# A change to a kernel

A Trainium2 kernel in raw Bass for eight cores. Each change is traced through the code before it is run; then its result is given, and at the end why.

## The inputs

From the reference program:

~~~python
kernel_name = 'mk_seq_preln_d1_jaxref_2048_e87a02'
def setup_inputs(seed: int = 0):
    np.random.seed(seed)
    _w = jnp.asarray
    def _L0_attn_setup():
        import jax, jax.numpy as jnp
        import numpy as np
        H, DH, DR = (16, 128, 64)
        DN = DH - DR
        EPS = 1e-06
        def rmsnorm(x, w):
            return x * jax.lax.rsqrt(jnp.mean(x * x, axis=-1, keepdims=True) + EPS) * w
        def apply_rope(x, f):
            B, S, Hh, dr = x.shape
            xp = x.reshape(B, S, Hh, dr // 2, 2)
            x0, x1 = (xp[..., 0], xp[..., 1])
            cos, sin = (f[..., 0], f[..., 1])
            r0 = x0 * cos - x1 * sin
            r1 = x0 * sin + x1 * cos
            return jnp.stack([r0, r1], axis=-1).reshape(B, S, Hh, dr)
        key = jax.random.key(seed)
        ks = jax.random.split(key, 6)
        B, S, D, DL = (2, 2048, 2048, 512)
        x = jax.random.normal(ks[0], (B, S, D), jnp.float32)
        pos = jnp.arange(S, dtype=jnp.float32)[:, None]
        inv = 1.0 / 10000.0 ** (jnp.arange(0, DR, 2, dtype=jnp.float32) / DR)
        theta = pos * inv
        freqs = jnp.stack([jnp.cos(theta), jnp.sin(theta)], axis=-1)
        sc = lambda k, sh: jax.random.normal(k, sh, jnp.float32) * 0.02
        wq_w = sc(ks[1], (H * DH, D))
        wq_b = jnp.zeros((H * DH,), jnp.float32)
        wkv_a_w = sc(ks[2], (DL, D))
        wkv_b_w = sc(ks[3], (2 * H * DH, DL))
        norm_w = jnp.ones((DL,), jnp.float32)
        out_w = sc(ks[4], (D, H * DH))
        out_b = jnp.zeros((D,), jnp.float32)
        return dict(x=x, freqs=freqs, wq_w=wq_w, wq_b=wq_b, wkv_a_w=wkv_a_w, wkv_b_w=wkv_b_w, norm_w=norm_w, out_w=out_w, out_b=out_b)
    _L0_attn_in = _L0_attn_setup()
    def _L0_ffn_setup():
        import jax, jax.numpy as jnp
        import numpy as np
        B, S, H, I = (1, 64, 2048, 6144)
        def _quantized_matmul(x, w, scale):
            wq = w.astype(jnp.float8_e4m3fn).astype(x.dtype)
            y = jnp.einsum('bsi,io->bso', x, wq)
            return y * scale
        key = jax.random.key(seed)
        ks = jax.random.split(key, 7)
        return {'x': jax.random.normal(ks[0], (B, S, H), dtype=jnp.float32), 'gate_w': jax.random.normal(ks[1], (H, I), dtype=jnp.float32) * 0.02, 'up_w': jax.random.normal(ks[2], (H, I), dtype=jnp.float32) * 0.02, 'down_w': jax.random.normal(ks[3], (I, H), dtype=jnp.float32) * 0.02, 'gate_scale': jax.random.uniform(ks[4], (I,), dtype=jnp.float32, minval=0.5, maxval=1.5), 'up_scale': jax.random.uniform(ks[5], (I,), dtype=jnp.float32, minval=0.5, maxval=1.5), 'down_scale': jax.random.uniform(ks[6], (H,), dtype=jnp.float32, minval=0.5, maxval=1.5)}
    _L0_ffn_in = _L0_ffn_setup()
    _d = {
        "L0_attn_x": _L0_attn_in["x"],
        "L0_attn_freqs": _L0_attn_in["freqs"],
        "L0_attn_wq_w": _L0_attn_in["wq_w"],
        "L0_attn_wq_b": _L0_attn_in["wq_b"],
        "L0_attn_wkv_a_w": _L0_attn_in["wkv_a_w"],
        "L0_attn_wkv_b_w": _L0_attn_in["wkv_b_w"],
        "L0_attn_norm_w": _L0_attn_in["norm_w"],
        "L0_attn_out_w": _L0_attn_in["out_w"],
        "L0_attn_out_b": _L0_attn_in["out_b"],
        "L0_ffn_gate_w": _L0_ffn_in["gate_w"],
        "L0_ffn_up_w": _L0_ffn_in["up_w"],
        "L0_ffn_down_w": _L0_ffn_in["down_w"],
        "L0_ffn_gate_scale": _L0_ffn_in["gate_scale"],
        "L0_ffn_up_scale": _L0_ffn_in["up_scale"],
        "L0_ffn_down_scale": _L0_ffn_in["down_scale"],
    }
    _x0 = _d["L0_attn_x"]
    _d["L0_attn_x"] = jax.random.normal(jax.random.fold_in(jax.random.key(seed), 1), (4, 2048, 2048), dtype=_x0.dtype)
    del _x0
    return _d
~~~

## The kernel

This version passes the check below. Parts that the changes do not touch are left out, as marked.

~~~python
import numpy as np
import ml_dtypes
import contextlib
import concourse.bass as bass
import concourse.mybir as mybir
from concourse.bass_utils import run_bass_kernel_spmd
from concourse.alu_op_type import AluOpType as Op
F32 = mybir.dt.float32
BF16 = mybir.dt.bfloat16
FP8 = mybir.dt.float8e4
I32 = mybir.dt.int32
AFT = mybir.ActivationFunctionType
# ... lines 13 to 68 left out
def head_plan(h):
    steps = [[] for _ in range(12)]
    ends = [[] for _ in range(12)]
    def put(s, job, b, lo, n):
        steps[s].append((job, b, lo, n))
        if lo + n == UNITS[job[0]]:
            ends[s].append(job)
    n = h + 1
    at = 0
# ... lines 78 to 95 left out
    if h == 15:
        for s, d, lo, n in ([(s, 0, 2 * s, 2) for s in range(6)] + [(s, 1, 3 * s - 18, 3) for s in range(6, 10)]
                            + [(10, 0, 12, 3), (11, 1, 12, 3)]):
            put(s, ("P", 0, d), 7 - d, lo, n)
# ... lines 100 to 107 left out
KIND_COUNT = {
    "T": lambda n, half: 2 * n + half + 1,
# ... lines 110 to 119 left out
def build_nc():
# ... lines 121 to 142 left out
    A = bass.AP
    place = [16512]
    def at(name, cols, dt, offset):
        return nc.alloc_sbuf_tensor_at(name, [128, cols], dt, offset=offset)
# ... lines 147 to 149 left out
    o_xqt = take(32768)
# ... lines 151 to 154 left out
    o_vb1 = take(16640)
    o_kb = take(8192)
    o_wq = take(12288)
    o_wk = take(2048)
    o_wv = take(8192)
    o_ksq = take(4096)
# ... lines 161 to 163 left out
    o_qb = take(4096)
    o_bc = take(8192)
    o_cf = take(1024)
    o_cb = take(1024)
    o_small = take(2816)
    XQT = at("XQT", 16384, BF16, o_xqt)
    OT = at("OT", 16384, BF16, o_ot)
    LATT = at("LATT", 8192, BF16, o_latt)
    VB = [at("VBa", 8320, BF16, o_vb0), at("VBb", 8320, BF16, o_vb1)]
    KB = [at("KBa", 2048, BF16, o_kb), at("KBb", 2048, BF16, o_kb + 4096)]
    QB = [at("QBa", 1024, BF16, o_qb), at("QBb", 1024, BF16, o_qb + 2048)]
    WQ = [at(f"WQ{i}", 2048, BF16, o_wq + 4096 * i) for i in range(3)]
    WK = [at(f"WK{i}", 512, BF16, o_wk + 1024 * i) for i in range(2)]
    WV = [at(f"WV{i}", 2048, BF16, o_wv + 4096 * i) for i in range(2)]
    KSQ = at("KSQ", 2048, BF16, o_ksq)
    QSQ = at("QSQ", 1024, BF16, o_qsq)
    ON = [at("ONa", 512, BF16, o_on), at("ONb", 512, BF16, o_on + 1024)]
    P = [at(f"P{i}", 1024, BF16, o_p + 2048 * i) for i in range(4)]
    X = [at(f"X{i}", 2048, F32, o_ot + 8192 * i) for i in range(4)]
    XOT = [at("XOTa", 4096, BF16, o_wq + 4096), at("XOTb", 4096, BF16, o_vb0 + 8320)]
    XOTL = at("XOTL", 8192, BF16, o_vb1)
    WKVA = [at(f"WKVA{i}", 2048, BF16, o_wolo + 4096 * i) for i in range(4)]
    WST = [at(f"WST{i}", 2048, F32, (o_vb0, o_vb1)[i // 2] + 8192 * (i % 2)) for i in range(4)]
    LATU = [at("LATUa", 2048, F32, o_wolo + 16384), at("LATUb", 2048, F32, o_bc)]
    LSQ = at("LSQ", 2048, BF16, o_wolo + 24576)
    DIAG = at("DIAG", 512, F32, o_wolo + 28672)
    XH = [at(f"XH{i}", 2048, BF16, o_ksq + 4096 * i) for i in range(4)]
    WO = ([at(f"WO{i}", 2048, BF16, o_wolo + 4096 * i) for i in range(8)]
          + [at(f"WO{8 + i}", 2048, BF16, o_vb0 + 4096 * i) for i in range(4)]
          + [at(f"WO{12 + i}", 2048, BF16, (o_wv, o_wv + 4096, o_wq + 4096, o_wq + 8192)[i]) for i in range(4)])
    RES = [at("RES0", 2048, F32, o_latt), at("RES1", 2048, F32, o_latt + 8192), at("RES2", 2048, F32, o_kb),
           at("RES3", 2048, F32, o_ksq)]
# ... lines 196 to 212 stand in the diff
    SR = [at(f"SR{i}", 2048, BF16, o_vb1 + 8192 + 4096 * i) for i in range(2)]
    T24 = [at(f"T24{i}", 1024, BF16, o_vb1 + (24832 + 2048 * i if i < 4 else 20736 + 2048 * (i - 4))) for i in range(6)]
    T1R = [at(f"T1R{i}", 1024, BF16, o_vb1 + 33024 + 2048 * i) for i in range(2)]
    T3R = [at(f"T3R{i}", 1024, BF16, o_vb1 + 37120 + 2048 * i) for i in range(2)]
    MU = at("MU", 1024, F32, o_vb1 + 41216)
    RB = [at(f"RB{i}", 1024, F32, o_vb1 + 47360 + 4096 * i) for i in range(2)]
    OB = [at(f"OB{i}", 1024, F32, o_vb1 + 63744 + 4096 * i) for i in range(2)]
    OUT4 = [OB[0], OB[1], MU, M5C]
    DSC = [at(f"DSC{i}", 512, F32, o_vb1 + 71936 + 2048 * i) for i in range(2)]
    OUTB = at("OUTB", 2048, F32, o_bc)
    CF = at("CF", 256, F32, o_cf)
    CB = at("CB", 512, BF16, o_cb)
    IDF, WQB, NORMW, GSC, USC = CF[:, 0:128], CF[:, 128:144], CF[:, 144:148], CF[:, 148:196], CF[:, 196:244]
    IDB, ONES, MASK = CB[:, 0:128], CB[:, 128:256], A(CB, 256, [[512, 128], [128, 2], [1, 128]])
    so = [o_small]
    def small(name, cols, dt=F32):
        so[0] += 32 * (-(-cols * 4 // 32))
        return at(name, cols, dt, so[0] - 32 * (-(-cols * 4 // 32)))
    C2s = small("C2s", 16)
    M2s = small("M2s", 128)
    C2Q = small("C2Q", 16)
    WROPE = small("WROPE", 16)
    WQBG = small("WQBG", 16)
    EPSC = small("EPSC", 2)
    BNS = [small("BNSa", 24), small("BNSb", 24)]
    MV = small("MV", 48)
    SD = small("SD", 24)
    RSTD = small("RSTD", 24)
    VE = small("VE", 16)
    SHIFT = small("SHIFT", 16)
    MINUS = small("MINUS", 1)
    HALF = small("HALF", 1)
    NM = small("NM", 2, BF16)
    M2 = small("M2", 1)
    DG = small("DG", 2, BF16)
# ... lines 248 to 257 left out
    PS = es.enter_context(nc.psum_tensor("PS", [128, 4096], F32))
    def bank(i, lo=0, hi=512):
        return PS[:, i * 512 + lo:i * 512 + hi]
# ... lines 261 to 270 left out
    d_turn = [sem("d_turn0"), sem("d_turn1")]
# ... lines 272 to 277 left out
    d_spill = [sem(f"d_spill{i}") for i in range(4)]
# ... lines 279 to 286 left out
    v_xh = sem("v_xh")
# ... lines 288 to 304 left out
    v_tb = sem("v_tb")
    v_s2 = sem("v_s2")
    v_s4 = sem("v_s4")
# ... lines 308 to 313 left out
    g_s1 = sem("g_s1")
    g_s3 = sem("g_s3")
# ... lines 316 to 360 left out
    t_m3 = sem("t_m3")
    t_m4 = sem("t_m4")
    t_m5 = sem("t_m5")
    t_m6 = sem("t_m6")
    t_m7 = sem("t_m7")
# ... lines 366 to 375 left out
    order = [(("T", n, half), 6 + half) for n in range(12) for half in range(2)]
    order += first_plan()
    for h in range(16):
        for st in PLAN[h][0]:
            order += [(job, b) for job, b, lo, _ in st if lo == 0]
# ... lines 381 to 405 left out
        qb, j = (0, s) if s < 4 else (1, s - 4)
# ... lines 407 to 413 left out
    def p_ap(gs, lo, n):
        return A(P[gs % 4], lo, [[1024, 128], [512, 2], [1, n]])
    def out_bank(t, d):
        return (7, 6, 0, 1)[d] if t == 0 else (2 + d) % 4
    def ffn_bank(u, which):
        return ((4, 5, 6, 7), (2, 3, 0, 1))[u % 2]["abcd".index(which)]
    def a_raw(u, row, half):
        lo = 2048 * row + 1024 * half
        return W8[u % 4][:, lo:lo + 1024]
    def s_sum(u, k):
        return WS[u % 2][:, 1024 * (k - 1):1024 * k]
# ... lines 425 to 427 left out
    def raw(k, row, half):
        lo = 2048 * row + 1024 * half
        return RW[k][:, lo:lo + 1024]
    def a_block(k, row, qb):
        return A(FUSE, (8 * k + row) * 1024 + qb * 512, [[49152, 128], [2048, 4], [1, 512]])
    def s_block(t, lo=0):
        return A(t, lo, [[t.shape[1], 128], [512, 4], [1, 512]])
# ... lines 435 to 437 left out
    OUT_ORDER = ((1, 1), (0, 0), (0, 1), (1, 0))
    OUT_BANK = (None, BA, BB, BC)
    def out_place(dram, n, t0=0, nt=4):
        g, i = divmod(n, 4)
        qb, half = OUT_ORDER[i]
        return A(dram, (qb * 4 + t0) * 128 * 2048 + half * 1024 + g * 256, [[2048, 128], [128 * 2048, nt], [1, 256]])
    def four_tiles(t, lo=0, nt=4):
        return A(t, lo, [[1024, 128], [256, nt], [1, 256]])
    def bank_tiles(b, nt=4):
        return A(PS, b * 512, [[4096, 128], [256, nt], [1, 256]])
    def scale_of(n, nt=4):
        g, i = divmod(n, 4)
        return A(DSC[g % 2], OUT_ORDER[i][1] * 256, [[512, 128], [0, nt], [1, 256]])
    def sync_prog(e):
# ... lines 452 to 456 left out
        def turn_late(n):
            e.wait_ge(*normalised(n))
            e.dma_start_transpose(out=A(XOTL, (n - 12) * 128, [[8192, 128], [512, 16], [1, 128]]),
# ... lines 460 to 462 left out
        for half in range(2):
            e.dma_start(out=X[0][:, half * 1024:(half + 1) * 1024],
                        in_=xq_d.ap()[0:128, half * 1024:(half + 1) * 1024]).then_inc(d_first[half], 16)
# ... lines 466 to 493 left out
        e.dma_start(out=OUTB[:, :], in_=A(outb_d, 0, [[0, 128], [1, 2048]])).then_inc(d_outb, 16)
        def load_res(t):
            e.dma_start(out=RES[t % 4][:, :], in_=xq_d.ap()[t * 128:(t + 1) * 128, :]).then_inc(d_r[t % 4], 16)
        def turn_heads(h, qb):
            e.wait_ge(v_on, 4 * h + 2 * qb + 2)
            e.dma_start_transpose(out=A(OT, h * 1024 + qb * 512, [[16384, 128], [128, 4], [1, 128]]),
# ... lines 500 to 512 left out
        for qb in range(2):
            e.wait_ge(d_heads[qb], 256)
        load_res(3)
        for t in range(8):
            e.wait_ge(v_add, 4 * (t + 1))
            e.dma_start(out=res_d.ap()[t * 128:(t + 1) * 128, :], in_=RES[t % 4][:, :]).then_inc(d_spill[t % 4], 16)
            e.wait_ge(v_xh, 16 - len(NORM_ON_ACT) + t + 1)
            e.dma_start_transpose(out=A(X2T, t * 128, [[16384, 128], [1024, 16], [1, 128]]),
                                  in_=XH2[t % 2][:, :]).then_inc(d_turn[t % 2], 16)
            if t < 4:
                e.wait_ge(d_spill[t % 4], 16)
                load_res(t + 4)
        for i in range(4):
            e.wait_ge(d_spill[i], 32)
        e.wait_ge(t_m3, 48)
        e.wait_ge(v_fuse, 96)
        def load_scale(g):
            e.dma_start(out=A(DSC[g % 2], 0, [[512, 128], [256, 2], [1, 256]]),
                        in_=A(dsc_d, g * 256, [[0, 128], [1024, 2], [1, 256]])).then_inc(d_dsc[g % 2], 16)
# ... lines 532 to 550 left out
    def gpsimd_prog(e):
        def rstd(n):
            e.wait_ge(v_var, n + 1)
            e.tensor_tensor(VE[:, n:n + 1], MV[:, 2 * n + 1:2 * n + 2], EPSC[:, 0:1], Op.add).then_inc(g_ve, 1)
            e.wait_ge(g_ve, n + 1)
            e.tensor_tensor(RSTD[:, n:n + 1], VE[:, n:n + 1], HALF[:, 0:1], Op.pow).then_inc(g_rstd, 1)
            if n in NORM_ON_ACT:
                e.tensor_tensor(SHIFT[:, n:n + 1], MV[:, 2 * n:2 * n + 1], MINUS[:, 0:1], Op.mult).then_inc(g_minus, 1)
                e.wait_ge(g_rstd, n + 1)
                e.wait_ge(g_minus, normalised(n)[1])
                e.tensor_tensor(SHIFT[:, n:n + 1], SHIFT[:, n:n + 1], RSTD[:, n:n + 1], Op.mult).then_inc(g_shift, 1)
# ... lines 562 to 568 left out
        def load_wo(c0, c1):
            for c in range(c0, c1):
# ... lines 571 to 573 left out
        def first_sums(u):
            e.wait_ge(d_gu[u % 4], 16 * (u // 4 + 1))
            if u >= 2:
                e.wait_ge(t_m5, u - 1)
                e.wait_ge(v_s2, u - 1)
            e.tensor_tensor(s_sum(u, 1), a_raw(u, 1, 0), a_raw(u, 1, 1), Op.add).then_inc(g_s1, 1)
            if u >= 2:
                e.wait_ge(t_m7, u - 1)
            e.tensor_tensor(s_sum(u, 3), a_raw(u, 0, 0), a_raw(u, 1, 0), Op.subtract).then_inc(g_s3, 1)
        def load_top(g, k):
            e.dma_start(out=RW[k][:, 0:2048], in_=dn_d.ap()[g, :, k * 4096:k * 4096 + 2048]).then_inc(d_rp[k], 16)
        def load_low(g, k):
            e.dma_start(out=RW[k][:, 2048:4096],
# ... lines 587 to 598 left out
        rstd(8)
        rstd(9)
        rstd(10)
        rstd(11)
        rstd(12)
        rstd(13)
        rstd(14)
        rstd(15)
        for h in range(1, 16):
            if h == 1:
                e.wait_ge(t_lat, 12)
            elif h >= 3:
                e.wait_ge(t_q, count(("Q", h - 3, 1)))
            e.dma_start(out=WQ[h % 3][:, :], in_=wq_d.ap()[h, :, :]).then_inc(d_wq[h % 3], 16)
            if h >= 2:
                e.wait_ge(t_k, count(("K", h - 2, 3)))
            e.dma_start(out=WK[h % 2][:, :], in_=wk_d.ap()[h, :, :]).then_inc(d_wk[h % 2], 16)
            if h in (1, 3, 7):
                g = (0, 1, 3, 7).index(h)
                if g >= 2:
                    e.wait_ge(t_v, count(("V", g - 2, 15)))
                e.dma_start(out=WV[g % 2][:, :], in_=wv_d.ap()[g, :, :]).then_inc(d_wv[g % 2], 16)
            if 4 <= h < 8:
                load_wo(2 * (h - 4), 2 * (h - 4) + 2)
        e.wait_ge(t_v, count(("V", 3, 15)))
        for c in range(8, 16):
            if c >= 14:
                e.wait_ge(t_q, count(("Q", c - 1, 1)))
            e.wait_ge(t_av, 144 + 3 * (c - 8))
            load_wo(c, c + 1)
        e.wait_ge(t_av, 192)
        for u in range(2):
# ... lines 631 to 642 stand in the diff
            e.wait_ge(v_s4, u - 1)
            if u < 46:
                load_unit(u + 2)
            else:
                load_top(0, u - 46)
                load_low(0, u - 46)
        e.wait_ge(t_m4, 47)
        e.wait_ge(v_s4, 47)
# ... lines 651 to 662 stand in the diff
            for k in range(6):
                i = 6 * g + k + 1
                e.wait_ge(t_e1, i)
                e.wait_ge(v_e1, i)
                e.wait_ge(v_e3, i)
                load_top(g + 1, k)
            for k in range(6):
                i = 6 * g + k + 1
                e.wait_ge(t_e2, i)
                e.wait_ge(t_e3, i)
                e.wait_ge(v_e4, i)
                load_low(g + 1, k)
        for k in range(6):
            e.wait_ge(d_rp[k], 64)
            e.wait_ge(d_rq[k], 64)
    def vector_prog(e):
        nch = [0]
        def chain(ins):
            nch[0] += 1
            ins.then_inc(v_chain, 1)
            e.wait_ge(v_chain, nch[0])
        def stats(n):
            if n > 0:
                e.wait_ge(d_x[n % 4], x_count(n))
            for k in range(4):
                if n == 0 and k % 2 == 0:
                    e.wait_ge(d_first[k // 2], 16)
                ins = e.bn_stats(BNS[n % 2][:, 6 * k:6 * k + 6], X[n % 4][:, k * 512:(k + 1) * 512])
            chain(ins)
            e.bn_aggr(MV[:, 2 * n:2 * n + 2], BNS[n % 2][:, 0:24]).then_inc(v_var, 1)
        def normalise(n):
            e.wait_ge(g_rstd, n + 1)
            if n >= 4:
                e.wait_ge(t_t, count(("T", n - 4, 1)))
            e.tensor_scalar(XH[n % 4][:, :], X[n % 4][:, :], MV[:, 2 * n:2 * n + 1], RSTD[:, n:n + 1],
                            Op.subtract, Op.mult).then_inc(v_xh, 1)
        def diagonal(tb):
# ... lines 700 to 704 left out
            for i in range(4):
                ins = e.tensor_scalar(DIAG[:, i * 128:(i + 1) * 128], IDF, RSL[:, 4 * tb + i:4 * tb + i + 1], None,
                                      Op.mult)
            ins.then_inc(v_diag, 1)
        def latent(tb):
            e.wait_ge(t_bc, tb + 1)
            for dl in range(4):
                e.wait_ge(s_lat, 4 * tb + dl + 1)
                e.tensor_mul(LATT[:, dl * 2048 + tb * 512:dl * 2048 + tb * 512 + 512],
                             LATU[tb % 2][:, dl * 512:(dl + 1) * 512], bank(5)).then_inc(v_latt, 1)
        def evict(job):
            kind = job[0]
            b = ring(job)
            if kind == "Q":
                _, h, qb = job
                e.wait_ge(t_q, count(job))
                e.tensor_scalar(QB[h % 2][:, qb * 512:(qb + 1) * 512], bank(b), WROPE[:, h:h + 1],
                                WQBG[:, h:h + 1], Op.mult, Op.add).then_inc(v_q, 1)
# ... lines 723 to 730 left out
            elif kind == "V":
# ... lines 732 to 735 left out
                e.tensor_copy(A(VB[g % 2], tt * 4 * VW, [[8320, 128], [VW, 4], [1, 128]]),
                              bank(b)).then_inc(v_v, 1)
            elif kind == "N":
                e.wait_ge(t_n, count(job))
                e.tensor_reduce(NM[:, 0:1], bank(b, 0, 16), AX.X, Op.max)
                e.tensor_reduce(NM[:, 1:2], bank(b, 16, 24), AX.X, Op.max).then_inc(v_n, 1)
            elif kind == "X":
                e.wait_ge(t_x, count(job))
                chain(e.tensor_reduce(M2[0:2, 0:1], PS[0:2, b * 512:b * 512 + 128], AX.X, Op.max))
                e.tensor_scalar(DG[0:2, 0:2], IDF[0:2, 0:2], M2[0:2, 0:1], None, Op.mult).then_inc(v_x, 1)
            elif kind == "Y":
                h = job[1]
                e.wait_ge(t_y, count(job))
                chain(e.tensor_copy(NBS[:, 0:2], bank(b, 0, 2)))
                chain(e.tensor_scalar(XX[:, 0:1], NBS[:, 0:1], NBS[:, 1:2], None, Op.mult))
                chain(e.tensor_scalar(Y0[:, 0:1].bitcast(I32), XX[:, 0:1].bitcast(I32), 1, None,
                                      Op.logical_shift_right))
                chain(e.tensor_scalar(Y0[:, 0:1].bitcast(I32), Y0[:, 0:1].bitcast(I32), float(SQRT_MAGIC), None,
                                      Op.add))
                chain(e.reciprocal(YR[:, 0:1], Y0[:, 0:1]))
                chain(e.scalar_tensor_tensor(YT[:, 0:1], XX[:, 0:1], YR[:, 0:1], Y0[:, 0:1], Op.mult, Op.add))
                if h >= 2:
                    e.wait_ge(s_exp, 12 * (h - 1))
                e.tensor_scalar(NEGB[:, h % 2:h % 2 + 1], YT[:, 0:1], -0.5 * SS * ROUND_UP, None, Op.mult).then_inc(v_y, 1)
# ... lines 760 to 764 left out
        def heads_out(gs):
# ... lines 766 to 771 left out
            chain(e.reciprocal(RL[:, 2 * bk:2 * bk + 2], A(PS, b * 512 + 128, [[4096, 128], [256, 2]])))
            if bk == 0 and h > 0:
                e.wait_ge(d_heads[qb], 16 * h)
            for k in range(2):
                ins = e.tensor_scalar(ON[qb][:, (2 * bk + k) * 128:(2 * bk + k + 1) * 128],
                                      bank(b, 256 * k, 256 * k + 128), RL[:, 2 * bk + k:2 * bk + k + 1], None, Op.mult)
# ... lines 778 to 786 left out
        def value_ones():
            for g in range(2):
                e.wait_ge(t_lat, 16)
                e.memset(A(VB[g], 128, [[8320, 128], [VW, 64]]), 1.0).then_inc(v_ones, 1)
# ... lines 791 to 832 left out
        latent(3)
        evict(PLANNED[13])
        evict(PLANNED[14])
        evict(PLANNED[15])
        evict(PLANNED[16])
        evict(PLANNED[17])
        evict(PLANNED[18])
        evict(PLANNED[19])
        evict(PLANNED[20])
        evict(PLANNED[22])
        evict(PLANNED[21])
        evict(PLANNED[23])
        evict(PLANNED[24])
        def add(t, d):
            r = RES[t % 4]
            if d == 0:
                e.wait_ge(v_res, t + 1)
            e.wait_ge(t_p, 4 * t + d + 1)
            e.tensor_add(r[:, d * 512:(d + 1) * 512], bank(out_bank(t, d)), r[:, d * 512:(d + 1) * 512]).then_inc(v_add, 1)
            e.wait_ge(v_add, 4 * t + d + 1)
            ins = e.bn_stats(BNS[t % 2][:, 6 * d:6 * d + 6], r[:, d * 512:(d + 1) * 512])
            if d == 3:
                chain(ins)
                e.bn_aggr(MV[:, 32 + 2 * t:34 + 2 * t], BNS[t % 2][:, 0:24]).then_inc(v_var, 1)
        def second_sum(u):
            e.wait_ge(g_s1, u + 1)
            if u >= 2:
                e.wait_ge(t_m6, u - 1)
                e.wait_ge(v_s4, u - 1)
            e.tensor_tensor(s_sum(u, 2), s_sum(u, 1), a_raw(u, 0, 0), Op.subtract).then_inc(v_s2, 1)
        def fourth_sum(u):
            e.wait_ge(v_s2, u + 1)
# ... lines 865 to 878 stand in the diff
                e.wait_ge(d_r[t % 4], 16 * (t // 4 + 1))
            r = RES[t % 4][:, q * 512:(q + 1) * 512]
            ins = e.tensor_add(r, r, OUTB[:, q * 512:(q + 1) * 512])
            if q == 3:
                ins.then_inc(v_res, 1)
        mask(0)
        for h in range(16):
            for s in range(12):
                gs = h * 12 + s
                for part in DVE_ORDER:
                    if part == "evict":
                        for job in PLAN[h][1][s]:
                            evict(job)
                    elif part == "mask" and gs + 1 < 192:
                        mask(gs + 1)
                    elif part == "heads" and gs > 0:
                        heads_out(gs - 1)
                if h == 15 and 6 <= s < 10:
                    residual(0, s - 6)
        heads_out(191)
        for t in range(8):
# ... lines 900 to 905 stand in the diff
            if t >= 2:
# ... lines 907 to 937 stand in the diff
            e.scalar_tensor_tensor(fuse_at(p, row, qb), up, USC[:, io:io + 1], SIL[2 * row + qb][:, :],
                                   Op.mult, Op.mult).then_inc(v_fuse, 1)
        def first_fold(p):
            e.wait_ge(v_fuse, 4 * p + 4)
            e.tensor_tensor(fuse_at(p, 0, 1), fuse_at(p, 0, 1), fuse_at(p, 1, 1), Op.add).then_inc(v_f1, 1)
        def second_fold(p):
            e.wait_ge(v_f1, p + 1)
            e.tensor_tensor(fuse_at(p, 0, 1), fuse_at(p, 0, 1), fuse_at(p, 0, 0), Op.subtract).then_inc(v_f2, 1)
        def t1_down(g, k):
            i = 6 * g + k
            e.wait_ge(d_rp[k], 16 * (g + 1))
            if i >= 2:
                e.wait_ge(t_e5, i - 1)
                e.wait_ge(v_e2, i - 1)
            e.tensor_tensor(T1R[i % 2][:, :], raw(k, 0, 1), raw(k, 0, 0), Op.subtract).then_inc(v_e1, 1)
        def t2_down(g, k):
            i = 6 * g + k
            e.wait_ge(d_rq[k], 16 * (g + 1))
            e.wait_ge(v_e1, i + 1)
            if g > 0:
                e.wait_ge(t_e4, i - 5)
            e.tensor_tensor(T24[k][:, :], raw(k, 1, 1), T1R[i % 2][:, :], Op.subtract).then_inc(v_e2, 1)
        def t3_down(g, k):
            i = 6 * g + k
            e.wait_ge(d_rq[k], 16 * (g + 1))
            if i >= 2:
                e.wait_ge(t_e7, i - 1)
            e.tensor_tensor(T3R[i % 2][:, :], raw(k, 1, 1), raw(k, 0, 1), Op.subtract).then_inc(v_e3, 1)
        def t4_down(g, k):
            i = 6 * g + k
            e.wait_ge(v_e2, i + 1)
            e.wait_ge(t_e6, i + 1)
            e.tensor_tensor(T24[k][:, :], raw(k, 1, 0), T24[k][:, :], Op.subtract).then_inc(v_e4, 1)
        def s1_down(g, k):
# ... lines 972 to 977 left out
            e.tensor_tensor(s_block(SR[k % 2]), a_block(k, 0, 1), a_block(k, 0, 0), Op.add).then_inc(v_sr, 1)
        def s4_down(g, k):
# ... lines 980 to 984 left out
            e.tensor_tensor(s_block(SR[k % 2]), a_block(k, 1, 0), a_block(k, 0, 1), Op.subtract).then_inc(v_sr, 1)
        def s3_down(k):
            e.wait_ge(t_m3, 48)
            e.wait_ge(v_f2, 4 * k + 4)
            e.tensor_tensor(s_block(S3K, 2048 * k), a_block(k, 1, 1), a_block(k, 0, 1), Op.subtract).then_inc(v_sk, 1)
        def scaled(n):
# ... lines 991 to 1000 left out
            e.tensor_tensor(four_tiles(OUT4[i]), src, scale_of(n), Op.mult).then_inc(v_free[i], 1)
# ... lines 1002 to 1019 left out
        for u in range(48):
            p, up = divmod(u, 2)
            if u == 16:
                e.wait_ge(d_spill[0], 32)
                e.wait_ge(d_spill[1], 32)
# ... lines 1025 to 1027 left out
            e.wait_ge(t_m6, u + 1)
            e.tensor_add(U2[:, :], bank(ffn_bank(u, "b")), M1C[up][:, :]).then_inc(v_u2, 1)
# ... lines 1030 to 1035 left out
            e.wait_ge(t_m7, u + 1)
# ... lines 1037 to 1039 left out
            e.tensor_add(U3[:, :], bank(ffn_bank(u, "c")), U2[:, :]).then_inc(v_u3, 1)
            e.wait_ge(t_m5, u + 1)
            e.wait_ge(v_u3, u + 1)
            c22, c21, c12 = (U3, U3, U3) if up else CG
            e.tensor_add(c22[:, :], bank(ffn_bank(u, "d")), U3[:, :]).then_inc(v_c22, 1)
            if up:
# ... lines 1046 to 1048 left out
                fuse(p, 0, 0, bank(ffn_bank(u, "a")), 2)
# ... lines 1050 to 1060 left out
            e.tensor_add(c21[:, :], bank(ffn_bank(u, "c")), U2[:, :]).then_inc(v_c21, 1)
# ... lines 1062 to 1064 left out
            e.wait_ge(t_m3, u + 1)
            if up:
                e.wait_ge(v_fuse, 4 * p + 3)
            e.tensor_add(c12[:, :], bank(ffn_bank(u, "d")), U2[:, :]).then_inc(v_c12, 1)
# ... lines 1069 to 1108 left out
        for part in range(2):
            e.wait_ge(t_e4, 24 + part)
            e.tensor_tensor(four_tiles(M5C, 512 * part, 2), bank_tiles(BC + part, 2), scale_of(15, 2),
                            Op.mult).then_inc(v_free[3], 1)
# ... lines 1113 to 1116 left out
    def scalar_prog(e):
# ... lines 1118 to 1121 left out
        def transposed(n):
            if n == 8:
                e.wait_ge(s_cast, 4)
            for half in range(2):
                job = ("T", n, half)
                e.wait_ge(t_t, count(job))
                if n < 8:
                    out = A(XQT, half * 8 * 1024 + n * 128, [[16384, 128], [1024, 8], [1, 128]])
                else:
                    out = A(XOT[half], (n - 8) * 128, [[4096, 128], [512, 8], [1, 128]])
# ... lines 1132 to 1138 left out
        def lat_out(tb, dl):
# ... lines 1140 to 1142 left out
            e.activation(LSQ[:, dl * 512:(dl + 1) * 512], bank(lat_bank(tb, dl)), AFT.Square).then_inc(s_lsq, 1)
            if tb > 1:
                e.wait_ge(v_latt, 4 * (tb - 1))
            e.activation(LATU[tb % 2][:, dl * 512:(dl + 1) * 512], bank(lat_bank(tb, dl)), AFT.Identity,
# ... lines 1147 to 1150 left out
        def rms(tb):
            e.wait_ge(t_ss, tb + 1)
            e.activation(SDL[:, 4 * tb:4 * tb + 4], bank(4, 0, 4), AFT.Sqrt, bias=EPSC[:, 1:2],
                         scale=1.0 / 512).then_inc(s_rs, 1)
        def evict(job):
            if job[0] == "K":
                _, h, tb = job
                e.wait_ge(t_k, count(job))
                e.activation(KB[h % 2][:, tb * 512:(tb + 1) * 512], bank(ring(job)), AFT.Identity).then_inc(s_k, 1)
            elif job[0] == "V" and value_on_act(job[1], job[2]):
                _, g, tt = job
                e.wait_ge(t_v, count(job))
                e.activation(A(VB[g % 2], tt * 4 * VW, [[8320, 128], [VW, 4], [1, 128]]), bank(ring(job)),
                             AFT.Identity).then_inc(s_v, 1)
        def exps(gs):
# ... lines 1166 to 1172 left out
            e.activation(p_ap(gs, off, w), A(PS, (gs % 2) * 1024 + off, [[4096, 128], [512, 2], [1, w]]), AFT.Exp,
# ... lines 1174 to 1242 left out
        def keep_m1(u):
# ... lines 1244 to 1246 left out
            e.activation(M1C[u % 2][:, :], bank(ffn_bank(u, "a")), AFT.Identity).then_inc(s_m1, 1)
        def silu(p, row, qb, gate):
            io = 2 * p + row
            e.activation(SIL[2 * row + qb][:, :], gate, AFT.Silu, scale=GSC[:, io:io + 1]).then_inc(s_silu, 1)
        keep_m1(0)
        keep_m1(1)
        for u in range(48):
            if u >= 2:
                keep_m1(u)
            if u % 2 == 0:
# ... lines 1257 to 1262 left out
                silu(p, 0, 0, bank(ffn_bank(u, "a")))
# ... lines 1264 to 1276 left out
    def tensor_prog(e):
# ... lines 1278 to 1281 left out
        def rope_sum():
            e.wait_ge(v_c2, 1)
            e.matmul(bank(5, 0, 16), M2s[0:64, :], C2Q[0:64, 0:16], start=True, stop=True).then_inc(t_rope, 1)
        def transposes(n, xh):
            e.wait_ge(*normalised(n))
            for half in range(2):
                job = ("T", n, half)
                ring_free(job)
                for k in range(8):
                    c = half * 8 + k
                    mm = e.matmul(bankb(ring(job))[:, k * 128:(k + 1) * 128], xh[:, c * 128:(c + 1) * 128], IDB,
                                  is_transpose=True, start=(k == 0), stop=(k == 7))
                mm.then_inc(t_t, 1)
# ... lines 1295 to 1300 left out
        def lat(tb, dl, lo=0, hi=512):
            if lo == 0:
# ... lines 1303 to 1308 left out
            if tb < 3:
                e.wait_ge(s_t, 8 * tb + hi // 64)
            else:
                for i in range(hi // 128):
                    e.wait_ge(d_late[i], 16)
            for c in range(16):
                x = XQT[:, c * 1024 + tb * 512 + lo:c * 1024 + tb * 512 + hi] if tb < 2 else xh_block(c, tb)
                mm = e.matmul(bank(lat_bank(tb, dl), lo, hi), WKVA[dl][:, c * 128:(c + 1) * 128], x,
                              start=(c == 0), stop=(c == 15))
            if hi == 512:
                mm.then_inc(t_lat, 1)
        def sumsq(tb):
# ... lines 1321 to 1323 left out
            for i in range(4):
                for dl in range(4):
                    mm = e.matmul(bank(4, i, i + 1), LSQ[:, dl * 512 + i * 128:dl * 512 + (i + 1) * 128], ONES[:, 0:1],
                                  start=(i == 0 and dl == 0), stop=(dl == 3), skip_group_check=True)
            mm.then_inc(t_ss, 1)
        def broadcast(tb):
# ... lines 1330 to 1332 left out
            e.matmul(bank(5), ONEF[:, :], DIAG[:, :], start=True, stop=True).then_inc(t_bc, 1)
        def work(job, lo, n):
            kind = job[0]
            b = ring(job)
            last = lo + n == UNITS[kind]
            if lo == 0:
# ... lines 1339 to 1343 left out
            if kind == "Q":
                _, h, qb = job
                if lo == 0 and qb == 0:
                    e.wait_ge(d_wq[h % 3], 16 * (h // 3 + 1))
                for c in range(lo, lo + n):
                    mm = e.matmul(bank(b), WQ[h % 3][:, c * 128:(c + 1) * 128], xh_block(c, qb),
                                  start=(c == 0), stop=(c == 15))
            elif kind == "K":
                _, h, tb = job
                if lo == 0 and tb == 0:
                    e.wait_ge(d_wk[h % 2], 16 * (h // 2 + 1))
                if lo == 0 and h == 0:
                    e.wait_ge(v_latt, 4 * (tb + 1))
                for dl in range(lo, lo + n):
                    mm = e.matmul(bank(b), WK[h % 2][:, dl * 128:(dl + 1) * 128],
                                  LATT[:, dl * 2048 + tb * 512:dl * 2048 + tb * 512 + 512],
                                  start=(dl == 0), stop=(dl == 3))
            elif kind == "V":
                _, g, tt = job
                if lo == 0 and tt == 0:
                    e.wait_ge(d_wv[g % 2], 16 * (g // 2 + 1))
                if lo == 0 and g == 0:
                    e.wait_ge(v_latt, 4 * (tt // 4 + 1))
                for dl in range(lo, lo + n):
                    mm = e.matmul(bank(b), LATT[:, dl * 2048 + tt * 128:dl * 2048 + (tt + 1) * 128],
                                  WV[g % 2][:, dl * 512:(dl + 1) * 512], start=(dl == 0), stop=(dl == 3))
            elif kind == "N":
                h = job[1]
                if lo == 0:
                    e.wait_ge(v_ksq, h + 1)
                    e.wait_ge(v_qsq, h + 1)
                for k in range(8 * lo, 8 * (lo + n)):
                    sq = KSQ[:, k * 128:(k + 1) * 128] if k < 16 else QSQ[:, (k - 16) * 128:(k - 15) * 128]
                    mm = e.matmul(bank(b, k, k + 1), sq, ONES[:, 0:1], start=(k == 0), stop=(k == 23))
            elif kind == "X":
                e.wait_ge(v_n, job[1] + 1)
                mm = e.matmul(PS[0:2, b * 512:b * 512 + 128], NM[:, 0:2], IDB, start=True, stop=True)
            elif kind == "Y":
                e.wait_ge(v_x, job[1] + 1)
                mm = e.matmul(bank(b, 0, 2), CB[0:2, 128:256], DG[0:2, 0:2], start=True, stop=True)
            else:
                _, t, d = job
                for c in range(lo, lo + n):
# ... lines 1387 to 1390 left out
                    mm = e.matmul(bank(b), OT[:, c * 1024 + t * 128:c * 1024 + (t + 1) * 128],
                                  WO[c][:, d * 512:(d + 1) * 512], start=(c == 0), stop=(c == 15))
            if last:
                mm.then_inc(ENDED[kind], 1)
        def scores(gs):
# ... lines 1396 to 1401 left out
            for o in range(2):
                mm = e.matmul(PS[:, (gs % 2) * 1024 + o * 512 + off:(gs % 2) * 1024 + o * 512 + 512],
                              KB[h % 2][:, o * 1024 + j * 128:o * 1024 + (j + 1) * 128],
                              QB[h % 2][:, qb * 512 + off:qb * 512 + 512], start=True, stop=True)
            mm.then_inc(t_s, 1)
        def values(gs):
# ... lines 1408 to 1420 left out
            for i in range(i0, 4):
# ... lines 1422 to 1424 left out
                for o in range(2):
                    mm = e.matmul(bank(4 + bk, 256 * (i % 2), 256 * (i % 2) + 129),
                                  P[gs % 4][:, o * 512 + i * 128:o * 512 + (i + 1) * 128],
                                  A(VB[g % 2], ((o * 8 + j) * 4 + h % 4) * VW, [[8320, 128], [1, 129]]),
                                  start=(j == 0 and o == 0 and i % 2 == 0),
                                  stop=(j == 4 * qb + i and o == 1), skip_group_check=True)
            mm.then_inc(t_av, 1)
        e.wait_ge(d_idb, 16)
        def first(i):
# ... lines 1434 to 1455 left out
        first(0)
# ... lines 1457 to 1462 left out
        first(1)
        first(2)
        transposes(10, XH[2])
        sumsq(1)
        first(3)
        first(4)
        transposes(11, XH[3])
        first(5)
# ... lines 1471 to 1473 left out
        first(6)
        lat(2, 2)
        first(7)
        first(8)
        lat(2, 3)
        first(9)
        sumsq(2)
        first(10)
# ... lines 1482 to 1487 left out
        first(11)
        first(12)
        broadcast(3)
        first(13)
        first(14)
        first(15)
        first(16)
        first(17)
        first(18)
        first(19)
        first(20)
        first(21)
        first(22)
        first(23)
        first(24)
        scores(0)
        for h in range(16):
            for s in range(12):
                gs = h * 12 + s
                if gs + 1 < 192:
                    scores(gs + 1)
                for job, _, lo, n in PLAN[h][0][s]:
                    work(job, lo, n)
                if gs > 0:
                    values(gs - 1)
        values(191)
        work(("P", 0, 0), 15, 1)
        work(("P", 0, 1), 15, 1)
        for t in range(8):
            for d in range(4):
                if t == 0 and d < 2:
                    continue
                if t == 0:
                    e.wait_ge(s_exp, 191)
                elif t == 1 and d < 2:
                    e.wait_ge(s_exp, 192)
                else:
                    e.wait_ge(v_add, 4 * (t - 1) + d + 1)
                if t == 4 and d == 0:
                    e.wait_ge(d_heads[1], 256)
                for c in range(16):
# ... lines 1529 to 1543 stand in the diff
                e.wait_ge(v_fuse if u % 2 else s_silu, 4 * (u // 2) - 2)
            product(u, "a", a_raw(u, 0, 0), x2(0, 0), True).then_inc(t_m1, 1)
        def m2(u):
            e.wait_ge(s_m1, u + 1)
            product(u, "a", a_raw(u, 0, 1), x2(1, 0), False).then_inc(t_m2, 1)
        def m6(u):
            e.wait_ge(v_s2, u + 1)
            if u >= 2:
                e.wait_ge(v_u2, u - 1)
            product(u, "b", s_sum(u, 2), ts(T2), True).then_inc(t_m6, 1)
        def m7(u):
            e.wait_ge(g_s3, u + 1)
            if u >= 2:
                e.wait_ge(v_c21, u - 1)
            product(u, "c", s_sum(u, 3), x2(0, 1), True).then_inc(t_m7, 1)
        def m5(u):
# ... lines 1560 to 1566 stand in the diff
        def m3(u):
            e.wait_ge(v_s4, u + 1)
            e.wait_ge(v_c22, u + 1)
            product(u, "d", s_sum(u, 4), x2(1, 1), False).then_inc(t_m3, 1)
        for i in range(2):
            e.wait_ge(d_turn[i], 32)
        m1(0)
        e.wait_ge(v_add, 32)
# ... lines 1575 to 1586 stand in the diff
        m7(1)
        m5(1)
        m4(1)
        m3(1)
        for u in range(2, 48):
            m1(u)
            m6(u)
            m7(u)
            m5(u)
            m2(u)
            m4(u)
            m3(u)
        def fused(row, qb):
            return lambda k, j, t: FUSE[:, (2 * (4 * k + j) + row) * 1024 + qb * 512 + t * 128:
                                        (2 * (4 * k + j) + row) * 1024 + qb * 512 + (t + 1) * 128]
        def summed(k, j, t):
            return SR[k % 2][:, j * 512 + t * 128:j * 512 + (t + 1) * 128]
        def third(k, j, t):
            return S3K[:, (4 * k + j) * 512 + t * 128:(4 * k + j) * 512 + (t + 1) * 128]
        def chunk(b, k, rows, cols, first, t0=0, t1=4):
            for t in range(t0, t1):
                for j in range(4):
                    mm = e.matmul(bank(b + t // 2, 256 * (t % 2), 256 * (t % 2) + 256), rows(k, j, t),
                                  cols[:, 256 * j:256 * (j + 1)],
                                  start=(first and k == 0 and j == 0 and t % 2 == 0), stop=(k == 5 and j == 3),
                                  skip_group_check=True)
            return mm
        def e1(g, k):
            e.wait_ge(d_rp[k], 16 * (g + 1))
            e.wait_ge(v_fuse, 16 * (k + 1))
            if k == 0:
                if g == 0:
# ... lines 1619 to 1690 left out
def kernel(L0_attn_x, L0_attn_freqs, L0_attn_wq_w, L0_attn_wq_b, L0_attn_wkv_a_w,
# ... lines 1692 to 1698 left out
    def strips(w, n, width):
        k = w.shape[1] // 128
        return con(w.reshape(n, width, k, 128).transpose(0, 3, 2, 1)).reshape(n, 128, k * width)
# ... lines 1702 to 1749 left out
~~~

## The check

Each version is built for the chip and then run in the instruction-level simulator with its race detector on. The run must end, and the outputs must be finite and agree with the reference within bounds. A version can fail by a data race, a semaphore race, a deadlock, NaN or inf, wrong values, a read of memory that it has not written, or a refusal by the build. The simulator fills memory that was never written with NaN and refuses most reads of bytes that still belong to an earlier tile.

## Change 1, to the kernel above

~~~diff
--- before.py
+++ after.py
@@ -196,17 +196,17 @@
     XH2 = [at("XHa", 2048, BF16, o_p), at("XHb", 2048, BF16, o_p + 4096)]
     X2T = at("X2T", 16384, BF16, o_xqt)
     W8 = [at(f"W8{i}", 4096, FP8, (o_vb1, o_vb1 + 4096, o_p, o_p + 4096)[i]) for i in range(4)]
-    WS = [at("WSa", 4096, BF16, o_vb1 + 8192), at("WSb", 4096, BF16, o_ksq)]
-    T1 = at("T1", 4096, BF16, o_wq)
+    WS = [at("WSa", 4096, BF16, o_vb1 + 8192), at("WSb", 4096, BF16, o_kb)]
+    T1 = [at("T1a", 2048, BF16, o_wq), at("T1b", 2048, BF16, o_qb)]
     T2 = at("T2", 4096, BF16, o_wq + 8192)
-    T4 = at("T4", 4096, BF16, o_kb)
+    T4 = at("T4", 4096, BF16, o_ksq)
     M1C = [at("M1Ca", 512, F32, o_wv + 2048), at("M1Cb", 512, F32, o_bc + 6144)]
     U2 = at("U2", 512, F32, o_wv + 4096)
     U3 = at("U3", 512, F32, o_wv + 6144)
     CG = [at(f"CG{i}", 512, F32, o_bc + 2048 * i) for i in range(3)]
     FUSE = at("FUSE", 49152, BF16, o_ot)
-    SIL = [at(f"SIL{i}", 512, BF16, o_qb + 1024 * i) for i in range(4)]
-    RW = [at(f"RW{i}", 4096, FP8, (o_vb1, o_vb1 + 4096, o_vb1 + 55552, o_vb1 + 16640, o_vb1 + 59648, o_xqt + 24576)[i])
+    SIL = [at(f"SIL{i}", 512, BF16, o_wq + 4096 + 1024 * i) for i in range(4)]
+    RW = [at(f"RW{i}", 4096, FP8, (o_vb1, o_vb1 + 4096, o_vb1 + 55552, o_vb1 + 59648, o_vb1 + 16640, o_xqt + 24576)[i])
           for i in range(6)]
     S3K = at("S3K", 12288, BF16, o_xqt)
     M5C = at("M5C", 1024, F32, o_xqt + 28672)
@@ -631,12 +631,12 @@
             e.wait_ge(v_add, 8 + 4 * u)
             load_unit(u)
         first_sums(0)
-        for i in range(2):
-            e.wait_ge(d_turn[i], 64)
+        e.wait_ge(d_spill[2], 32)
+        first_sums(1)
+        e.wait_ge(d_turn[0], 64)
         load_unit(2)
+        e.wait_ge(d_turn[1], 64)
         load_unit(3)
-        e.wait_ge(d_spill[3], 32)
-        first_sums(1)
         for u in range(2, 48):
             first_sums(u)
             e.wait_ge(t_m4, u - 1)
@@ -651,12 +651,12 @@
         load_top(0, 2)
         load_low(0, 2)
         e.wait_ge(t_m4, 48)
+        e.wait_ge(v_s4, 48)
         load_top(0, 3)
         load_low(0, 3)
-        e.wait_ge(v_s4, 48)
+        e.wait_ge(t_m3, 48)
         load_top(0, 4)
         load_low(0, 4)
-        e.wait_ge(t_m3, 48)
         load_top(0, 5)
         load_low(0, 5)
         for g in range(3):
@@ -865,14 +865,31 @@
             if u >= 2:
                 e.wait_ge(t_m3, u - 1)
             e.tensor_tensor(s_sum(u, 4), a_raw(u, 0, 1), s_sum(u, 2), Op.subtract).then_inc(v_s4, 1)
+        def x2_part(half, qb, c0, n, lo, width):
+            return A(X2T, (8 * half + c0) * 1024 + 512 * qb + lo, [[16384, 128], [1024, n], [1, width]])
+        def t1_part(i, lo, width):
+            return A(T1[i], lo, [[2048, 128], [512, 4], [1, width]])
+        def t_part(t, c0, n, lo, width):
+            return A(t, c0 * 512 + lo, [[4096, 128], [512, n], [1, width]])
         def t1_sum(k):
-            e.tensor_tensor(A(T1, k * 128, [[4096, 128], [512, 8], [1, 128]]),
-                            A(X2T, 512 + k * 128, [[16384, 128], [1024, 8], [1, 128]]),
-                            A(X2T, k * 128, [[16384, 128], [1024, 8], [1, 128]]), Op.subtract).then_inc(v_tb, 1)
-        def t2_sum(k):
-            e.tensor_tensor(A(T2, k * 128, [[4096, 128], [512, 8], [1, 128]]),
-                            A(X2T, 8 * 1024 + 512 + k * 128, [[16384, 128], [1024, 8], [1, 128]]),
-                            A(T1, k * 128, [[4096, 128], [512, 8], [1, 128]]), Op.subtract).then_inc(v_tb, 1)
+            for i in range(2):
+                e.tensor_tensor(t1_part(i, k * 128, 128), x2_part(0, 1, 4 * i, 4, k * 128, 128),
+                                x2_part(0, 0, 4 * i, 4, k * 128, 128), Op.subtract).then_inc(v_tb, 1)
+        def t2_sum(lo, width):
+            for i in range(2):
+                e.tensor_tensor(t_part(T2, 4 * i, 4, lo, width), x2_part(1, 1, 4 * i, 4, lo, width),
+                                t1_part(i, lo, width), Op.subtract).then_inc(v_tb, 1)
+        def t3_sum(k):
+            e.tensor_tensor(x2_part(0, 1, 0, 8, k * 128, 128), x2_part(1, 1, 0, 8, k * 128, 128),
+                            x2_part(0, 1, 0, 8, k * 128, 128), Op.subtract).then_inc(v_tb, 1)
+        def t4_sum(lo, width):
+            e.tensor_tensor(t_part(T4, 0, 8, lo, width), x2_part(1, 0, 0, 8, lo, width),
+                            t_part(T2, 0, 8, lo, width), Op.subtract).then_inc(v_tb, 1)
+        def early_sums(k):
+            e.wait_ge(d_turn[k % 2], 48 + 16 * (k // 2))
+            t1_sum(k)
+            e.wait_ge(v_tb, 3 * k + 2)
+            t3_sum(k)
         def residual(t, q):
             if q == 0:
                 e.wait_ge(d_outb, 16)
@@ -900,6 +917,12 @@
             r = RES[t % 4]
             for d in range(4):
                 add(t, d)
+                if t == 6 and d == 2:
+                    early_sums(0)
+                if t == 7 and d == 1:
+                    early_sums(1)
+                if t == 7 and d == 2:
+                    early_sums(2)
             e.wait_ge(v_var, 16 + t + 1)
             e.wait_ge(s_sd, t + 1)
             chain(e.reciprocal(RSTD[:, 16 + t:17 + t], SD[:, 16 + t:17 + t]))
@@ -907,31 +930,27 @@
                 e.wait_ge(d_turn[t % 2], 16 * (t // 2))
             e.tensor_scalar(XH2[t % 2][:, :], r[:, :], MV[:, 32 + 2 * t:33 + 2 * t], RSTD[:, 16 + t:17 + t],
                             Op.subtract, Op.mult).then_inc(v_xh, 1)
-            if t < 7:
+            if t < 6:
                 for q in range(4):
                     residual(t + 1, q)
-            if t == 5:
+            if t == 3:
                 second_sum(0)
                 fourth_sum(0)
-        for i in range(2):
-            e.wait_ge(d_turn[i], 48 + 16 * (i == 0))
-        for k in range(3):
-            t1_sum(k)
-        for k in range(3):
-            e.wait_ge(v_tb, k + 1)
-            t2_sum(k)
+            if t == 5:
+                for q in range(4):
+                    residual(7, q)
+        e.wait_ge(v_tb, 8)
+        t2_sum(0, 384)
+        e.wait_ge(v_tb, 11)
+        e.wait_ge(d_spill[3], 32)
+        t4_sum(0, 384)
         e.wait_ge(d_turn[1], 64)
         t1_sum(3)
-        e.wait_ge(v_tb, 7)
-        t2_sum(3)
-        b12 = A(X2T, 512, [[16384, 128], [1024, 8], [1, 512]])
-        b22 = A(X2T, 8 * 1024 + 512, [[16384, 128], [1024, 8], [1, 512]])
-        b21 = A(X2T, 8 * 1024, [[16384, 128], [1024, 8], [1, 512]])
-        e.tensor_tensor(b12, b22, b12, Op.subtract).then_inc(v_tb, 1)
-        e.wait_ge(v_tb, 8)
-        e.wait_ge(d_spill[2], 32)
-        e.tensor_tensor(A(T4, 0, [[4096, 128], [512, 8], [1, 512]]), b21,
-                        A(T2, 0, [[4096, 128], [512, 8], [1, 512]]), Op.subtract).then_inc(v_tb, 1)
+        e.wait_ge(v_tb, 14)
+        t2_sum(384, 128)
+        t3_sum(3)
+        e.wait_ge(v_tb, 16)
+        t4_sum(384, 128)
         def fuse(p, row, qb, up, n):
             e.wait_ge(s_silu, 4 * p + n)
             io = 2 * p + row
@@ -1529,15 +1548,17 @@
                     mm = e.matmul(bank(out_bank(t, d)), OT[:, c * 1024 + t * 128:c * 1024 + (t + 1) * 128],
                                   WO[c][:, d * 512:(d + 1) * 512], start=(c == 0), stop=(c == 15))
                 mm.then_inc(t_p, 1)
-        def product(u, which, weights, moving, first):
+        def product(u, which, weights, moving, first, lo=0, hi=512):
             for c in range(8):
-                mm = e.matmul(bank(ffn_bank(u, which)), weights[:, c * 128:(c + 1) * 128], moving(c),
+                mm = e.matmul(bank(ffn_bank(u, which), lo, hi), weights[:, c * 128:(c + 1) * 128], moving(c)[:, lo:hi],
                               start=(first and c == 0), stop=(c == 7), skip_group_check=True)
             return mm
         def x2(half, qb):
             return lambda c: X2T[:, (8 * half + c) * 1024 + qb * 512:(8 * half + c) * 1024 + qb * 512 + 512]
         def ts(t):
             return lambda c: t[:, c * 512:(c + 1) * 512]
+        def ts1(c):
+            return T1[c // 4][:, (c % 4) * 512:(c % 4 + 1) * 512]
         def m1(u):
             e.wait_ge(d_gu[u % 4], 16 * (u // 4 + 1))
             if u >= 2:
@@ -1560,7 +1581,7 @@
             e.wait_ge(g_s1, u + 1)
             if u >= 2:
                 e.wait_ge(v_c12, u - 1)
-            product(u, "d", s_sum(u, 1), ts(T1), True).then_inc(t_m5, 1)
+            product(u, "d", s_sum(u, 1), ts1, True).then_inc(t_m5, 1)
         def m4(u):
             e.wait_ge(v_u3, u + 1)
             product(u, "c", a_raw(u, 1, 1), ts(T4), False).then_inc(t_m4, 1)
@@ -1575,12 +1596,18 @@
         m1(1)
         m2(0)
         m2(1)
-        e.wait_ge(v_tb, 8)
-        m6(0)
-        e.wait_ge(v_tb, 9)
-        m7(0)
-        m5(0)
-        e.wait_ge(v_tb, 10)
+        e.wait_ge(v_s2, 1)
+        e.wait_ge(g_s3, 1)
+        e.wait_ge(v_tb, 11)
+        product(0, "b", s_sum(0, 2), ts(T2), True, 0, 384)
+        product(0, "c", s_sum(0, 3), x2(0, 1), True, 0, 384)
+        product(0, "d", s_sum(0, 1), ts1, True, 0, 384)
+        e.wait_ge(v_tb, 16)
+        product(0, "b", s_sum(0, 2), ts(T2), False, 384, 512).then_inc(t_m6, 1)
+        e.wait_ge(v_tb, 17)
+        product(0, "c", s_sum(0, 3), x2(0, 1), False, 384, 512).then_inc(t_m7, 1)
+        product(0, "d", s_sum(0, 1), ts1, False, 384, 512).then_inc(t_m5, 1)
+        e.wait_ge(v_tb, 18)
         m4(0)
         m3(0)
         m6(1)
~~~

### Trace

1. The diff, in order.
   - Buffers: WSb moves from `o_ksq` to `o_kb`, and T4 from `o_kb` to `o_ksq`. T1 is split into T1a (`o_wq`) and T1b (`o_qb`). SIL moves to `o_wq + 4096`. RW3 and RW4 swap places.
   - gpsimd: `first_sums(1)` moves ahead of the d_turn waits, behind `d_spill[2]` 32. The d_turn waits are split between `load_unit(2)` and `load_unit(3)`.
   - gpsimd tail: `v_s4` 48 moves before RW3, and `t_m3` 48 before RW4.
   - vector: new part-wise sums on `v_tb`, now up to 18. `early_sums` run inside t = 6 and 7. `residual(7)` moves to t = 5 and the sums of unit 0 to t = 3.
   - tensor: `product` gains lo/hi, m5 reads `ts1`, and unit 0 is split at column 384 in banks 5, 6 and 7.

2. Layout relative to `o_vb1`: kb 16640, wq 24832, wk 37120, wv 39168, ksq 47360. RB at 47360 and OB at 63744 suggest qb = 63744, if ksq to p spans 8192 as RW2 and W8 imply. T1a is 4096 B at wq, SIL covers wq+4096 to +8192, and T2 covers wq+8192 to wv+2048, where M1Ca begins. Nothing here overlaps. T1b's 4096 B fill QBa and QBb exactly.

3. Are T1a and T1b written too early, at t = 6? Their old contents are WQ[0] (head 15) and QB. The vector engine has by then passed `e.wait_ge(t_p, 4 * t + d + 1)` with 27. Matmuls complete in program order, and the Q and score matmuls precede those, so the old reads are over. WO14 starts at wq+4096 and is untouched. T2 covers WO15 and WO12 but is written only after add(7, 3), which waits for t_p 32.

4. `v_tb` by hand. k=0: t1 gives 1 and 2, wait 2, t3 gives 3. k=1: 4, 5, wait 5, 6. k=2: 7, 8, wait 8, 9. Then wait 8; t2(0,384) gives 10, 11; wait 11; t4 gives 12; t1(3) gives 13, 14; wait 14; t2 gives 15, 16; t3(3) gives 17; wait 16; t4 gives 18. Each t3 overwrites b12 only after both t1 halves that read it. The tensor waits 11, 16, 17, 18 match their operands.

5. Do `early_sums` see transposed data? k=0 needs tiles 0 and 4: d_turn[0] 48 is turns 0, 2 and 4. k=1 needs tiles 1 and 5: d_turn[1] 48. k=2 needs tiles 2 and 6: d_turn[0] 64. No later turn on the same semaphore can be in flight, since its v_xh comes later on the vector queue. Turn 6 depends on v_xh of t = 6, issued before add(7, 0), so no cycle forms.

6. Split products: does the second half accumulate on stale PSUM? For u=0 the start at columns 0:384 clears the has_written bits of the whole 2 KiB bank, as the Trainium skill's PSUM page says. The 384:512 matmuls have `first` False, so c=0 finds clear bits and overwrites, and later c add. Meanwhile, of b12, T2 and T1, which the first halves read, the vector engine writes only columns 384:512, disjoint from the first halves.

7. `residual(7)` at t = 5: load_res(7) is issued on the sync queue at t = 3 after d_spill[3] 16, and `residual` waits d_r[3] 32. v_res still counts tiles in order: 7 after tile 6, 8 after tile 7. At t = 3, `second_sum(0)` waits for g_s1 1. `first_sums(0)` needs load_unit(1), hence v_add 12, reached at the end of t = 2. No deadlock.

8. `first_sums(1)` writes WSb. `s_sum(1, 1)` is the first 2048 B of o_kb and `s_sum(1, 3)` is bytes 4096 to 6144. The prior owner is `RES2`, 8192 B at `o_kb`, used for t = 2 and t = 6. For u = 1 the function itself waits only for d_gu[1]; the `u >= 2` waits are skipped. Before it stands `e.wait_ge(d_spill[2], 32)`. Which accesses of RES2 does that cover?
   - The spill DMA's read: yes.
   - add(6, d): yes, since the sync engine waited for v_add 28 before issuing the spill.
   - `bn_stats` of add(6, 3): this comes after the v_add 28 increment, so it is not covered.
   - `e.tensor_scalar(XH2[t % 2][:, :], r[:, :], ...)` at t = 6: it reads all of RES2 after waits on v_var, s_sd and the reciprocal, all following v_add 28. Not covered.

9. Does another chain reach Pool? The sync engine waits for v_xh of t = 6 only after issuing spill 6, to start turn 6. The v_xh wait passed before spill 6 is that of t = 5. Pool's own earlier waits are v_add 8 and 12, t_av 192 and d_gu. `d_turn[0]` 64, which would follow v_xh of t = 6, now stands after `first_sums(1)`. In the old order both d_turn 64 waits preceded the write, so that edge existed; moving the call removed it. The spill and the normalise are parallel branches from v_add 28. The Pool write is therefore unordered with the vector reads of RES2.

10. How likely is overlap in time? The spill moves 1 MiB, several microseconds by the Trainium skill's DMA fit (about 2 µs plus bytes over 436 GB/s). The vector branch is a bn_stats, an aggregate, a square root elsewhere, a reciprocal and a 2048-wide fp32 pass of perhaps 1.2 to 2.3 µs. The read may well end first, so values may come out right. That is timing and not an ordering; no semaphore carries it.

11. Remaining places.
    - T4 over RES3: the vector engine waits for d_spill[3] 32, and for `v_tb` 11, whose increments 10 and 11 are on t2(0,384), issued after its own normalise and bn_stats of t = 7.
    - load_unit(2) and load_unit(3) over XHa and XHb wait for d_turn[0] and d_turn[1] 64 respectively.
    - RW3 now covers W8[3]: last readers are m4(47) and the fourth sum, closed by t_m4 48 and v_s4 48.
    - RW4 covers sums 1 and 2 of unit 47, read before m3, closed by t_m3 48.
    - T24[0], T24[1] over T1a: the vector engine passed `e.wait_ge(t_m5, u + 1)` with 48. T24[2], T24[3] over SIL: the SIL readers are earlier vector fuses, and the vector engine waits for `v_fuse` 96 in `first_fold(23)` before it writes there.
    - The first waits of RB and OB stand partly in left-out lines; nothing is concluded from them.

12. Forecast: the sums, counts and split accumulation hold. The one fault is Pool's write of WSb in `first_sums(1)` against the vector reads of RES2 for t = 6, ordered by nothing once the d_turn waits moved below. It is a missing edge on every schedule, so a detector that follows semaphore order should report a data race. The remaining chance of passing rests on a detector that needs the accesses to come close in time.

Verdict before the run: it fails with a data race (chance of passing: 17 in 100).

### Result

The version failed with a data race.

~~~text
RaceCondition: Single-core race (core 0)
WRITE(WSb_118) without proper synchronization with prior op READ(RES2_108) which is DVE instruction #830, but this WRITE is only synchronized with DVE instructions through #826.
Prior Instruction I-2784 : DVE TensorScalarPtr out=[dt.bfloat16@XHa_110_set:[[2048, 128], [1, 2048]]] in=[dt.float32@RES2_108_set:[[2048, 128], [1, 2048]], dt.float32@MV_173_set+44:[[48, 128], [1, 1]], dt.float32@RSTD_175_set+22:[[24, 128], [1, 1]]] op0=AluOpType.subtract reverse0=False op1=AluOpType.mult reverse1=False apply_transpose=False is_tensor_scalar_addr=False is_scalar_tensor_tensor=False is_tensor_tensor_scan=False negate_second_output=False  update:S[v_xh]++1
Current Instruction I-616 :  PL TensorTensor out=[dt.bfloat16@WSb_118_set:[[4096, 128], [1, 1024]]] in=[dt.float8e4@W81_114_set+2048:[[4096, 128], [1, 1024]], dt.float8e4@W81_114_set+3072:[[4096, 128], [1, 1024]]] op=AluOpType.add  update:S[g_s1]++1
~~~

## Trying a fix

Steps 8 and 9 found it: Pool I-616 writes `s_sum(1, 1)` in `WSb` while synchronized only through DVE #826, and DVE #830, the normalise of t = 6, reads `RES2`. Pool needs the `v_xh` count of that normalise; a `d_turn[0]` wait would also hold it for the transpose.

~~~diff
--- before.py
+++ after.py
@@ -633,4 +633,5 @@
         first_sums(0)
         e.wait_ge(d_spill[2], 32)
+        e.wait_ge(v_xh, 16 - len(NORM_ON_ACT) + 7)
         first_sums(1)
         e.wait_ge(d_turn[0], 64)
~~~

The count is the one the sync engine uses for turn 6, so the wait covers #830 and the `bn_stats` before it; `d_spill[2]` still covers the spill. Both Pool sums of unit 1 follow. The normalise of t = 6 needs nothing from `first_sums(1)`, so no cycle forms. The remaining risk is a second race over the moved `T1b`, `SIL` or `T4`, whose neighbours stand partly in left-out lines. Chance of passing: 87 in 100.

The patched version passed the check.

The run confirms that the added `v_xh` wait supplies the missing edge; the patched version was not run on a chip. The patch cures the fault: Pool now waits for the normalise that reads `RES2`, but not for turn 6. The place of `first_sums(1)` ahead of the `d_turn` waits is kept. For the neighbours of the moved buffers that stand in left-out lines, the absence of a second race rests on the passing run alone.

## Why change 1 failed

The rule is the one that the message applies: a write must be synchronised with every earlier read of the same bytes, and a wait on one reader does not cover another that is not ordered before it. Before the change WSb lay over RES3. The wait for `d_turn[1]` 64 covered its last normalise, because turn 7 is issued only after the `v_xh` increment, and `d_spill[3]` 32 covered its spill.

On a chip nothing orders the pair. The 1 MiB spill probably outlasts the DVE branch, so harm there is possible but unclear; not run.

The trace in hindsight. Steps 8 and 9 decided it. One statement is false in its list: step 9, "Pool's own earlier waits are v_add 8 and 12, t_av 192 and d_gu". Pool also waits earlier on `t_v`, `t_q`, `t_k`, `v_var` and others; none printed covers the normalise of t = 6, so the finding stands. Step 8's `bn_stats` of add(6, 3) is indeed not covered by the wait, but it reads columns 1536 to 2047 of RES2 (bytes 6144 to 8191), and the Pool sums of unit 1 write only bytes 0 to 2047 and 4096 to 6143. So where steps 9 and 12 speak of the vector reads of RES2 they say too much: of the two uncovered reads, only the `tensor_scalar` shares bytes with the write. Step 2 inferred the qb offset from other printed offsets, because some of the `take` lines before it are left out, and step 10 is a timing estimate that no run tests. The pass of the patched version supports the `v_tb` counts and the split accumulation in the checker.

To carry over. When a buffer is moved over a tile that two consumers read, check that the writer's waits follow each consumer: a wait on the DMA that spills the tile does not cover a compute read that nothing orders before that DMA. Recheck this when a call is moved ahead of other waits.
